# A change to a kernel

A Trainium2 kernel in raw Bass. Each change is traced through the code before it is run; then its result is given, and at the end why.

## The inputs

From the reference program:

~~~python
kernel_name = 'mk_metaformer_d1_conv_nhwc256_r4_9af472'
~~~

The reference program's inputs, by name, type and shape:

~~~text
x: float32 [2, 32, 32, 64]
L0_conv_W_prep: float32 [64, 1280]
L0_conv_b_prep: float32 [1280]
L0_conv_intrinsic: float32 [8, 15, 15, 65]
L0_conv_W_fin: float32 [256, 64]
L0_conv_b_fin: float32 [64]
L0_ffn_Wr: float32 [64, 8]
L0_ffn_br: float32 [8]
L0_ffn_ln_g: float32 [8, 64]
L0_ffn_ln_b: float32 [8, 64]
L0_ffn_W1: float32 [8, 64, 256]
L0_ffn_b1: float32 [8, 256]
L0_ffn_W2: float32 [8, 256, 64]
L0_ffn_b2: float32 [8, 64]
~~~

## The kernel

This version passes the check below. Parts that the changes do not touch are left out, as marked.

~~~python
# ... lines 1 to 3 stand in the diff
F32 = mybir.dt.float32
F32R = mybir.dt.float32r
I32 = mybir.dt.int32
BF16 = mybir.dt.bfloat16
ALU = mybir.AluOpType
ACT = mybir.ActivationFunctionType
AX = mybir.AxisListType
P = 128
C = 64
NH, HD = 8, 32
WH = 8
WT = WH * WH
NW = 32
NPAIR = NW // 2
NG = NPAIR // 4
TOK = NW * WT
SIDE = 2 * WH - 1
NREL = SIDE * SIDE
NE, HID = 8, 256
EPS_C, EPS_T, EPS_S = 1e-6, 1e-5, 1e-5
QN, Q, K_, KM, V = range(5)
LAG = 16
SLOT = 8
def make_plan():
# ... lines 28 to 38 left out
        plan += [(("n", 2 * m + r), 2 * (m % 2) + r, 1) for r in range(2)]
    plan += [(("v", 0), 6, 1), (("v", 1), 7, 1), (("score", 0), 0, 1), (("score", 1), 1, 1)]
    plan += [(("s", tile), 2 + tile % 4, 1) for tile in range(16)]
# ... lines 42 to 47 stand in the diff
        if t % 2 == 0:
# ... lines 49 to 72 stand in the diff
    fills, drains = [0] * 8, [0] * 8
    open_part = {}
    for use, bank, readers in make_plan():
        if readers == 0:
            if bank not in open_part:
                open_part[bank] = drains[bank]
            before[use] = (bank, open_part[bank])
            continue
        before[use] = (bank, open_part.pop(bank, drains[bank]))
# ... lines 82 to 84 left out
    with ExitStack() as ctx:
        sem = lambda name: ctx.enter_context(nc.semaphore(name))
        bank_filled = [sem(f"bank{b}_filled") for b in range(8)]
        bank_drained = [sem(f"bank{b}_drained") for b in range(8)]
        PS = [ctx.enter_context(nc.psum_tensor(f"PS{b}", [P, 512], F32)) for b in range(8)]
        def filled(*use):
            return bank_filled[at_fill[use][0]], at_fill[use][1]
        def drained(*use):
            return bank_drained[at_drain[use][0]], at_drain[use][1]
        base = 16640
        arena = ctx.enter_context(nc.sbuf_tensor("arena", [P, (229344 - base - 512) // 4], F32))
        cursor = [base]
        def sb(name, shape, dt=F32, at=None):
            size = 2 if dt == BF16 else 4
            for n in shape[1:]:
                size *= n
            size = -(-size // 32) * 32
            where = at if at is not None else cursor
            t = nc.alloc_sbuf_tensor_at(name, shape, dt, offset=where[0])
            where[0] += size
            return t
        XR = sb("XR", [P, NPAIR, C])
# ... lines 107 to 111 left out
        W1E = sb("W1E", [P, 4 * HID])
        IDN = sb("IDN", [P, P])
# ... lines 114 to 116 left out
        TRI = sb("TRI", [P, NE, NE], BF16)
# ... lines 118 to 120 left out
        B2 = sb("B2", [P, 4])
        LNG = sb("LNG", [P, NE])
        LNB = sb("LNB", [P, NE])
        BRB = sb("BRB", [P, NE])
        WRs = sb("WRs", [P, NE])
        WRR = sb("WRR", [P, 2, NE], F32R)
        MV = sb("MV", [P, NPAIR, 2])
        RZ = sb("RZ", [P, 3, NG, 4])
        NHALF = sb("NHALF", [P, 32])
# ... lines 130 to 135 stand in the diff
        SQ = sb("SQ", [P, NPAIR, 512])
        y_at = [cursor[0]]
        Y = sb("Y", [P, SLOT, 8, P])
        late = [cursor[0]]
        TMG = sb("TMG", [P, 16, 512])
        WS = sb("WS", [C, 1024], at=sq_at)
        WT_ = sb("WT_", [P, 4, 2, 2, C], at=sq_at)
        REL = sb("REL", [P, 2, 2, NREL], at=sq_at)
        RB = sb("RB", [P, NREL], at=sq_at)
        TAM = sb("TAM", [P, SLOT, SIDE, SIDE], at=sq_at)
        BPS = sb("BPS", [P, SLOT], at=sq_at)
        VE = sb("VE", [P, NPAIR], at=sq_at)
        RS = sb("RS", [P, NPAIR], at=sq_at)
        RA = sb("RA", [P, NPAIR], at=sq_at)
        BNX = sb("BNX", [P, NPAIR, 6], at=sq_at)
        WARM = sb("WARM", [P, 1], at=sq_at)
# ... lines 152 to 160 stand in the diff
        VA = sb("VA", [P, 4, 4, 2], at=late)
        VB = sb("VB", [P, 4, 4, 2], at=late)
        RSC = sb("RSC", [P, 4, 4, 2], at=late)
# ... lines 164 to 170 stand in the diff
        PR = sb("PR", [P, 4, NE], at=late)
        Z2 = sb("Z2", [P, 4, 2, C], at=late)
        CG = sb("CG", [P, 4, NE, NE], at=late)
        CE = sb("CE", [P, 4, NE, NE], BF16, at=late)
        cursor[0] = max(cursor[0], late[0])
        BV = [sb(f"BV{n}", [P, 2, 4, 2, HD + 1]) for n in range(4)]
        early, w_at = [cursor[0]], [cursor[0]]
        XN = sb("XN", [P, NPAIR, 2, C], at=early)
        TAN = sb("TAN", [P, SLOT, SIDE, SIDE], at=early)
        TNT = TMG
        W1H = sb("W1H", [P, NE * HID], F32R, at=w_at)
        X2 = sb("X2", [P, TOK], F32R, at=w_at)
        W1L = sb("W1L", [P, NE * HID], F32R, at=w_at)
# ... lines 184 to 193 stand in the diff
        wv_in = sem("wv_in")
        w1e_in = sem("w1e_in")
        lnb_in = sem("lnb_in")
# ... lines 197 to 213 left out
        mv_ready = sem("mv_ready")
        rz_ready = sem("rz_ready")
# ... lines 216 to 222 left out
        on_ready = sem("on_ready")
        wrh_ready = sem("wrh_ready")
        wrr_ready = sem("wrr_ready")
        z2_ready = sem("z2_ready")
        x2hi_ready = sem("x2hi_ready")
# ... lines 228 to 235 stand in the diff
        sqp_ready = sem("sqp_ready")
        w1h_ready = sem("w1h_ready")
        w1l_ready = sem("w1l_ready")
        gate_done = sem("gate_done")
# ... lines 240 to 242 left out
        def twice(x):
            return x.unsqueeze(1).to_broadcast([P, 2, C])
        block = ctx.enter_context(nc.Block())
        @block.sync
        def _(sp):
# ... lines 248 to 258 left out
            for dst, src in ((B2[:, :], b2), (LNG[0:C, :], ln_g), (LNG[C:P, :], ln_g),
# ... lines 260 to 262 left out
                sp.dma_start(dst, src).then_inc(small_in, 16)
            for d in range(2):
                sp.dma_start(W1R[d * C:d * C + C, :, :], W1).then_inc(w1r_in, 16)
            for tile in range(16):
                sp.wait_ge(*drained("m", tile))
                sp.dma_start(moved.rearrange("g n f -> n g f")[P * tile:P * tile + P, :, :],
                             TMG[:, tile, :].rearrange("p (g f) -> p g f", g=2)).then_inc(moved_out, 16)
            sp.wait_ge(moved_out, 16 * 16)
            rows = moved.rearrange("g (i w) f -> (g i) w f", w=NW)
# ... lines 272 to 296 stand in the diff
        def _(pool):
            n = [0]
            def step(ins):
                n[0] += 1
                ins.then_inc(pool_step, 1)
                pool.wait_ge(pool_step, n[0])
            step(pool.memset(IDN[:, :], 0.0))
            pool.affine_select(out=IDN[:, :], in_=IDN[:, :], compare_op=ALU.not_equal, fill=1.0, base=0,
                               pattern=[[-1, P]], channel_multiplier=1).then_inc(consts_ready, 1)
            G = nc.gpsimd
# ... lines 307 to 329 left out
            nc.gpsimd.tensor_tensor(XR[:, :, :], XR[:, :, :], BFB[:, :].unsqueeze(1).to_broadcast([P, NPAIR, C]),
                                    ALU.add).then_inc(xb_ready, 1)
            pool.wait_ge(xb_ready, 1)
            step(pool.memset(ONES2[:, :], 0.0))
            step(pool.memset(ONES2[0:C, 0:1], 1.0))
            step(pool.memset(ONES2[C:P, 1:2], 1.0))
# ... lines 336 to 341 stand in the diff
                step(G.tensor_scalar(XM[:, win], XM[:, win], 1.0 / WT, None, ALU.mult))
                G.tensor_tensor(XC[:, 512 * j:512 * j + 512].rearrange("p (w o) -> p w o", o=WT), XF[:, win, :],
                                XM[:, win].unsqueeze(2).to_broadcast([P, 8, WT]), ALU.subtract).then_inc(xc_ready, 1)
            for m, v in enumerate(BV):
                step(pool.memset(v[:, :, :, :, :], 0.0))
                step(pool.memset(v[0:C, :, :, 0, HD:HD + 1], 1.0))
                pool.memset(v[C:P, :, :, 1, HD:HD + 1], 1.0).then_inc(bv_zeroed, 1)
                pool.wait_ge(bv_zeroed, m + 1)
            pool.wait_ge(moved_in, N_MOVED)
            for k in range(4):
                tile = HOPS[k]
                part = SCN[:, :, :, :, 4 * tile:4 * tile + 4].rearrange("p t b h u -> p (t b) h u")
# ... lines 354 to 377 stand in the diff
            def begin(*use):
                bank, count = before[use]
                if count:
                    pe.wait_ge(bank_drained[bank], count)
# ... lines 382 to 399 stand in the diff
                warm(7)
                pe.wait_ge(wprep_in, 16)
                weight_products(6, SLOT).then_inc(km_ready, 1)
            def weight_bias(lo, hi):
                nc.tensor.matmul(PS[6][:, C * lo:C * hi], IDN[:, :], BPS[:, lo:hi].unsqueeze(2).to_broadcast([P, hi - lo, C]),
                                 start=True, stop=False)
            def weight_products(lo, hi):
# ... lines 407 to 413 stand in the diff
                    nc.tensor.matmul(PS[7][:, 0:P], IDN[:, :], IDN[:, :], start=True, stop=True)
            def table(kind):
                n = 0 if kind == "tn" else 1
                for g in range(2):
                    for h in range(4):
                        rows = slice(HD * h, HD * h + HD)
                        ps = begin(kind, h) if g == 0 else PS[before[(kind, h)][0]]
# ... lines 421 to 425 left out
                    for h in range(4 if n == 0 else 0):
                        rows = slice(HD * h, HD * h + 2)
                        ps = PS[before[(kind, h)][0]]
# ... lines 429 to 510 left out
            for j in (0, 1, 3, 2):
# ... lines 512 to 515 left out
                ps = begin("xt", j)
                for n in range(4):
# ... lines 518 to 525 stand in the diff
                pe.wait_ge(*drained("xt", j))
            for m in range(8):
                pattern("m", m)
                if m == 1:
                    pe.wait_ge(*drained("wt"))
# ... lines 531 to 589 left out
            for t in range(LAG + 4 * NG + 2):
                for use, _, _ in pe_steps(t):
                    kind, a = use[0], use[1]
# ... lines 593 to 595 left out
                    elif kind == "score":
                        if a % 2 == 0:
                            scores(a)
                    elif kind == "b1":
# ... lines 600 to 606 stand in the diff
                        weighted(a)
                    elif kind == "ss":
# ... lines 609 to 611 left out
                    elif kind == "st":
                        pe.wait_ge(*drained("ss", a))
                        ps = begin("st", a)
# ... lines 615 to 617 left out
                    elif kind == "on":
                        half = use[2]
                        pe.wait_ge(on_ready, 4 * a + 2 * half + 2)
                        ps = begin("on", a, half)
# ... lines 622 to 639 left out
                    elif kind == "lg":
# ... lines 641 to 643 left out
                        ps = begin("lg", a)
                        for q in range(4):
                            lo = (4 * a + q) * P
# ... lines 647 to 649 left out
                    elif kind == "x2":
                        pe.wait_ge(z2_ready, a + 1)
                        ps = begin("x2", a)
                        for q in range(4):
                            m = nc.tensor.transpose(ps[:, q * P:q * P + P],
                                                    Z2[:, q, :, :].rearrange("p d c -> p (d c)"), IDN[:, :])
                        end(m, "x2", a)
# ... lines 657 to 664 stand in the diff
                            pe.wait_ge(w1l_ready, NE)
                        if a % 16 == 0:
                            pe.wait_ge(*drained("x2", a // 16))
# ... lines 668 to 670 left out
                    elif kind == "out":
                        last = a == NG - 1
                        pe.wait_ge(gate_done, 3 * a + (2 if last else 3))
                        ps = begin("out", a)
# ... lines 675 to 709 left out
        def _(act):
# ... lines 711 to 793 left out
            def hidden_act(n):
                u, r = divmod(n, 4)
                ep = u % 4
                c, d = divmod(r, 2)
                col = 2 * (2 * ep + d) + c
                act.wait_ge(*filled("h", n))
                if n >= 8:
                    act.wait_ge(*filled("e", u - 2))
# ... lines 802 to 815 stand in the diff
                        if half == 0 and j >= 1:
# ... lines 817 to 827 stand in the diff
                        value_copies(tv)
                if 1 <= t <= NPAIR:
                    a = t - 1
                    if a >= 8:
                        act.wait_ge(on_ready, a - 7)
                    act.wait_ge(*filled("o", a))
                    A(OR[:, a % 8, :, :, :].rearrange("p h w d -> p (h w d)"), PS[2 + a % 2][:, 0:264],
                      ACT.Copy).then_inc(bank_drained[2 + a % 2], 1)
                if 5 <= t and (t - 5) % 4 == 0 and (t - 5) // 4 < NG:
# ... lines 837 to 841 left out
                    A(SSB[:, :], PS[b][:, :], ACT.Copy).then_inc(bank_drained[b], 1)
# ... lines 843 to 845 left out
                if t < NPAIR and t % 2 == 0:
                    act.wait_ge(*drained("score", t))
                    A(SQ[:, t, :], SR[t % 3][:, :], ACT.Square).then_inc(sq_ready, 1)
                u = t - LAG
# ... lines 850 to 863 stand in the diff
            def step(ins):
                n[0] += 1
                ins.then_inc(dve_step, 1)
                dve.wait_ge(dve_step, n[0])
            V_ = nc.vector
            def moments(xin, j):
                for q in range(4):
                    last = V_.bn_stats(BNS[:, q, :], xin[:, q, :])
                step(last)
                for q in range(4):
                    last = V_.bn_aggr(MV[:, 4 * j + q, :], BNS[:, q, :])
                return last
            for j in range(NG):
                dve.wait_ge(x_in[j], 16)
                for q in range(4 * j, 4 * j + 4):
                    last = V_.bn_stats(BNX[:, q, :], XR[:, q, :])
# ... lines 880 to 927 left out
            for tile in range(16):
# ... lines 929 to 931 left out
                dve.wait_ge(*filled("s", tile))
                part = SCN[:, :, :, :, 4 * tile:4 * tile + 4].rearrange("p t b h u -> p (t b) h u")
                V_.tensor_tensor(part, PS[b][:, :].rearrange("p (h u w) -> p w h u", h=4, u=4), part,
                                 ALU.add).then_inc(bank_drained[b], 1)
            dve.wait_ge(*drained("s", 12))
            dve.wait_ge(*drained("s", 13))
            dve.wait_ge(*drained("s", 14))
# ... lines 939 to 952 stand in the diff
                    sums = OR[:, q0:q0 + 4, :, :, HD].rearrange("p q h w -> p q (h w)")
                    step(V_.scalar_tensor_tensor(out=VA[:, :, :, :].rearrange("p q h w -> p q (h w)"), in0=sums,
                                                 scalar=-1.0 / WT, in1=sums, op0=ALU.mult, op1=ALU.mult))
                    dve.wait_ge(*filled("st", j))
                    b = before[("st", j)][0]
# ... lines 958 to 992 stand in the diff
                        dve.wait_ge(sqp_ready if t % 2 == 0 else sq_ready, (t - 3) // 2 + 1)
                    dve.wait_ge(*filled("score", t))
                    V_.tensor_tensor(SR[t % 3][:, :].rearrange("p (h b o) -> p h b o", h=4, b=2),
# ... lines 996 to 1091 stand in the diff
    from concourse.bass_utils import run_bass_kernel_spmd
    a = {k: np.asarray(v) for k, v in inputs.items()}
    rel = a["L0_conv_intrinsic"].reshape(2, 4, NREL, 1 + 2 * HD)
# ... lines 1095 to 1120 left out
~~~

## The check

Each version is built for the chip and then run in the instruction-level simulator with its race detector on. The run must end, and the outputs must be finite and agree with the reference within bounds. A version can fail by a data race, a semaphore race, a deadlock, NaN or inf, wrong values, a read of memory that it has not written, or a refusal by the build. The simulator fills memory that was never written with NaN and refuses most reads of bytes that still belong to an earlier tile.

## Change 1, to the kernel above

~~~diff
--- before.py
+++ after.py
@@ -1,3 +1,4 @@
+import math
 from contextlib import ExitStack
 import concourse.bass as bass
 from concourse import mybir
@@ -42,6 +43,8 @@
     for step in range(LAG + NG * 4 + 2):
         plan += [(u, b, r) for u, b, r in pe_steps(step)]
     return plan
+def at_step(j, lag):
+    return 4 * j + lag + (1 if j >= 2 and 7 <= lag < 16 else 0)
 def pe_steps(t):
     s = []
     if t < NPAIR:
@@ -49,24 +52,26 @@
             s += [(("score", t), 0, 1), (("score", t + 1), 1, 1)] if t else []
             if t + 2 < NPAIR:
                 s += [(("v", t + 2), 6, 1), (("v", t + 3), 7, 1)]
-        if t == 0:
-            s += [(("b1", r), 4 + r, 1) for r in range(2)]
     if 1 <= t <= NPAIR:
         s.append((("o", t - 1), 2 + (t - 1) % 2, 1))
+    if 1 <= t <= 4:
+        s += [(("b1", t - 1, r), 4 + r, 1 if t == 4 else 0) for r in range(2)]
     def late(lag, *uses):
-        j, r = divmod(t - lag, 4)
-        return [((use[0], j) + use[1:], bank, 1) for use, bank in uses] if r == 0 and 0 <= j < NG else []
+        return [((use[0], j) + use[1:], bank, 1) for j in range(NG) if t == at_step(j, lag) for use, bank in uses]
     u = t - LAG
     if u < 0:
         return s + late(5, (("ss",), 4)) + late(9, (("on", 0), 5), (("on", 1), 3)) + late(6, (("st",), 5)) \
-            + late(10, (("y",), 4)) + late(14, (("x2",), 6)) + late(15, (("lg",), 7))
-    s += late(5, (("ss",), 7))
+            + late(10, (("y",), 4)) + late(13, (("x2",), 6)) + late(14, (("lg",), 7))
+    s += late(5, (("ss",), 6))
     if u < 4 * NG:
         s += [(("h", 4 * u + k), k, 1) for k in range(4)]
     if 1 <= u <= 4 * NG:
-        s.append((("e", u - 1), 5 - (u - 1) % 2, 1))
-    return s + late(9, (("on", 0), 6), (("on", 1), 7)) + late(14, (("x2",), 6)) + late(10, (("y",), 7)) \
-        + late(6, (("st",), 6)) + late(15, (("lg",), 7)) + late(16, (("gt",), 6)) + late(LAG + 5, (("out",), 6))
+        s.append((("gb", u - 1), 7, 1))
+    s += late(9, (("on", 0), 6))
+    if 1 <= u <= 4 * NG:
+        s.append((("e", u - 1), 4 + (u - 1) % 2, 1))
+    return s + late(9, (("on", 1), 7)) + late(13, (("x2",), 6)) + late(10, (("y",), 6)) \
+        + late(6, (("st",), 6)) + late(14, (("lg",), 7)) + late(16, (("gt",), 6)) + late(LAG + 5, (("out",), 6))
 def metaformer_kernel(nc, x, W_prep, b_prep, rel, rel0, W_fin, b_fin, Wr, br, ln_g, ln_b, W1, b1,
                       W2, b2, out):
     before, at_fill, at_drain = {}, {}, {}
@@ -130,6 +135,9 @@
         BNS = sb("BNS", [P, 4, 6])
         S2 = sb("S2", [P, 2])
         SEL = sb("SEL", [P, 2, P])
+        PICK = sb("PICK", [C, 4, P], F32R)
+        QM = sb("QM", [C, 4])
+        GH = sb("GH", [C, P], F32R)
         scn_at = [cursor[0]]
         SCN = sb("SCN", [P, NPAIR, 2, 4, WT])
         sq_at = [cursor[0]]
@@ -152,9 +160,10 @@
         NB = sb("NB", [P, NPAIR], at=sq_at)
         AT = sb("AT", [P, SLOT, C], at=sq_at)
         XM = sb("XM", [P, NW], at=sq_at)
+        PK = sb("PK", [C, 4, 2, C], at=sq_at)
         HOP = [sb(f"HOP{n}", [P, 512], at=sq_at) for n in range(2)]
         assert sq_at[0] <= y_at[0]
-        GB = nc.alloc_sbuf_tensor_at("GB", [P, 2, 4, 512], F32, offset=scn_at[0])
+        BD = [nc.alloc_sbuf_tensor_at(f"BD{n}", [C, 4, P], F32R, offset=scn_at[0] + 2048 * n) for n in range(2)]
         OR = sb("OR", [P, 8, 4, 2, HD + 1], at=late)
         ON = sb("ON", [P, 4, 2, 4, HD], at=late)
         ONT = sb("ONT", [P, 4, 2, P], at=late)
@@ -164,7 +173,7 @@
         PX = sb("PX", [P, 4, NE], at=late)
         M1 = sb("M1", [P, 4], at=late)
         AR = sb("AR", [P, 4, NE], at=late)
-        PG = [sb(f"PG{n}", [P, NE, 4], at=late) for n in range(2)]
+        PG = [sb(f"PG{n}", [P, 2, NE, 4], at=late) for n in range(2)]
         SR = [sb(f"SR{n}", [P, 512], at=late) for n in range(3)]
         SSB = sb("SSB", [P, 512], at=late)
         LG = sb("LG", [P, 4, NE], at=late)
@@ -184,10 +193,9 @@
         W1R = sb("W1R", [P, NE, HID], at=w_at)
         assert max(early[0], w_at[0]) <= 229344 - 512, (early, w_at)
         HR = [sb(f"HR{n}", [P, 512], at=y_at) for n in range(8)]
-        GT = [sb(f"GT{n}", [4 * NE, P], at=y_at) for n in range(2)]
+        GB = [sb(f"GB{n}", [P, 512], at=y_at) for n in range(2)]
         AC = [sb(f"AC{n}", [P, 512], at=y_at) for n in range(2)]
         GM = sb("GM", [P, 512], at=y_at)
-        gates = nc.dram_tensor("gates", [NG, 4, 2, 512], F32).ap()
         moved = nc.dram_tensor("moved", [2, WT * NW, 256], F32).ap()
         x_in = [sem(f"x_in{j}") for j in range(NG)]
         wprep_in = sem("wprep_in")
@@ -228,8 +236,9 @@
         arg_ready = sem("arg_ready")
         tanh_ready = sem("tanh_ready")
         gates_ready = sem("gates_ready")
-        gt_out = sem("gt_out")
-        gates_in = [sem(f"gates_in{ep}") for ep in range(4)]
+        pick_ready = sem("pick_ready")
+        gh_ready = sem("gh_ready")
+        bd_ready = sem("bd_ready")
         km_ready = sem("km_ready")
         xm_ready = sem("xm_ready")
         xc_ready = sem("xc_ready")
@@ -272,25 +281,9 @@
             for k in range(NPAIR // 2):
                 sp.dma_start(SCN[:, 2 * k:2 * k + 2, :, :, :].rearrange("p t b h o -> p (t b h o)"),
                              rows[:, 4 * k:4 * k + 4, :].rearrange("p w f -> p (w f)")).then_inc(moved_in, 16)
-            def send_gates(j):
-                sp.wait_ge(*drained("gt", j))
-                if j >= 2:
-                    sp.wait_ge(*drained("e", 4 * j - 5))
-                sp.dma_start(gates[j].rearrange("a d (q n) -> (a d q) n", q=4), GT[j % 2][:, :]).then_inc(gt_out, 16)
-                sp.wait_ge(gt_out, 16 * (j + 1))
-                for ep in range(4):
-                    if j:
-                        sp.wait_ge(gates_in[ep], 16 * j)
-                    sp.dma_start(GB[:, j % 2, ep, :],
-                                 gates[j, ep].unsqueeze(1).to_broadcast([2, C, 512])).then_inc(gates_in[ep], 16)
-            def send_result(j):
+            for j in range(NG):
                 sp.wait_ge(*drained("out", j))
                 sp.dma_start(out[:, 4 * j:4 * j + 4, :], XR[:, 4 * j:4 * j + 4, :]).then_inc(result_out, 16)
-            send_gates(0)
-            for j in range(1, NG):
-                send_gates(j)
-                send_result(j - 1)
-            send_result(NG - 1)
             sp.wait_ge(result_out, 16 * NG)
         HOPS = (1, 4, 7, 10)
         @block.gpsimd
@@ -336,6 +329,13 @@
             step(pool.memset(TRI[:, :, :], 1.0))
             pool.affine_select(out=TRI[:, :, :], in_=TRI[:, :, :], compare_op=ALU.is_gt, fill=0.0, base=0,
                                pattern=[[1, NE], [-1, NE]], channel_multiplier=0).then_inc(consts_ready, 1)
+            step(pool.memset(PK[:, :, :, :], 1.0))
+            step(pool.affine_select(out=PK[0:HD, :, :, :], in_=PK[0:HD, :, :, :], compare_op=ALU.is_gt, fill=0.0,
+                                    base=1, pattern=[[-8, 4], [-4, 2], [0, C]], channel_multiplier=1))
+            step(pool.affine_select(out=PK[0:HD, :, :, :], in_=PK[0:HD, :, :, :], compare_op=ALU.is_gt, fill=0.0,
+                                    base=4, pattern=[[8, 4], [4, 2], [0, C]], channel_multiplier=-1))
+            pool.tensor_copy(PK[HD:C, :, :, :], PK[0:HD, :, :, :]).then_inc(pick_ready, 1)
+            pool.wait_ge(pick_ready, 1)
             for j in range(NG):
                 win = slice(8 * j, 8 * j + 8)
                 pool.wait_ge(xm_ready, j + 1)
@@ -354,24 +354,23 @@
                 pool.wait_ge(*drained("s", tile))
                 G.tensor_tensor(part, HOP[k % 2][:, :].rearrange("p (h u w) -> p w h u", h=4, u=4), part,
                                 ALU.add).then_inc(hop_added, 1)
-            for t in range(NPAIR + 8):
+            for t in range(NPAIR + 9):
                 if t < NPAIR and t % 2:
                     pool.wait_ge(*drained("score", t))
                     G.tensor_tensor(SQ[:, t, :], SR[t % 3][:, :], SR[t % 3][:, :], ALU.mult).then_inc(sqp_ready, 1)
-                j, r = divmod(t - 11, 4)
-                if r == 0 and 0 <= j < NG:
+                for j in range(NG):
+                    if t != at_step(j, 11):
+                        continue
                     pool.wait_ge(mv_ready, j + 1)
-                    v, r1, r2 = MV[:, 4 * j:4 * j + 4, 1], RZ[:, 0, j, :], RZ[:, 1, j, :]
+                    v, r12, r1 = MV[:, 4 * j:4 * j + 4, 1], RZ[:, 0, j, :], RZ[:, 1, j, :]
                     work = RZ[:, 2, j, :]
-                    step(G.tensor_scalar(work, v, EPS_T, None, ALU.add))
-                    step(G.tensor_tensor(r1, work, NHALF[:, 0:4], ALU.pow))
-                    step(G.tensor_tensor(work, r1, r1, ALU.mult))
-                    step(G.tensor_tensor(work, work, v, ALU.mult))
-                    step(G.tensor_scalar(work, work, EPS_T, None, ALU.add))
-                    step(G.tensor_tensor(r2, work, NHALF[:, 0:4], ALU.pow))
-                    G.tensor_tensor(r1, r1, r2, ALU.mult).then_inc(rz_ready, 1)
+                    step(G.tensor_scalar(work, v, 1.0 + EPS_T, EPS_T * EPS_T, ALU.mult, ALU.add))
+                    G.tensor_tensor(r12, work, NHALF[:, 0:4], ALU.pow).then_inc(rz_ready, 1)
                     pool.wait_ge(rz_ready, 2 * j + 1)
-                    G.tensor_tensor(work, work, r2, ALU.mult).then_inc(rz_ready, 1)
+                    step(G.tensor_tensor(work, work, r12, ALU.mult))
+                    step(G.tensor_scalar(r1, v, EPS_T, None, ALU.add))
+                    step(G.tensor_tensor(r1, r1, NHALF[:, 0:4], ALU.pow))
+                    G.tensor_tensor(work, work, r1, ALU.mult).then_inc(rz_ready, 1)
                     pool.wait_ge(rz_ready, 2 * j + 2)
         @block.tensor
         def _(pe):
@@ -382,18 +381,16 @@
                 return PS[bank]
             def end(ins, *use):
                 ins.then_inc(bank_filled[at_fill[use][0]], 1)
-            def shift_bias():
-                begin("b1", 0)
-                begin("b1", 1)
-                for e in range(4):
-                    for c in range(2):
-                        for r in range(2):
-                            rows = slice(C * r, C * r + C)
-                            m = nc.tensor.matmul(PS[4 + r][:, 2 * e + c:2 * e + c + 1],
-                                                 W1E[rows, e * HID + c * P:e * HID + c * P + P],
-                                                 LNB[rows, 4 * r + e:4 * r + e + 1], start=True, stop=True)
-                            if (e, c) == (3, 1):
-                                end(m, "b1", r)
+            def shift_bias(e, r):
+                rows = slice(C * r, C * r + C)
+                if e == 0:
+                    begin("b1", 0, r)
+                for c in range(2):
+                    m = nc.tensor.matmul(PS[4 + r][:, 2 * e + c:2 * e + c + 1],
+                                         W1E[rows, e * HID + c * P:e * HID + c * P + P],
+                                         LNB[rows, 4 * r + e:4 * r + e + 1], start=True, stop=True)
+                if e == 3:
+                    end(m, "b1", 3, r)
             def weights():
                 begin("wt")
                 weight_bias(6, SLOT)
@@ -407,7 +404,7 @@
                 ps = PS[6]
                 for n_ in range(lo, hi):
                     m = nc.tensor.matmul(ps[:, n_ * C:n_ * C + C], WS[:, n_ * P:n_ * P + P], CEN[0:C, 0:C],
-                                         start=False, stop=(n_ == hi - 1))
+                                         start=False, stop=(n_ in (5, 7)))
                 return m
             def warm(times):
                 for _ in range(times):
@@ -518,8 +515,10 @@
                     m = nc.tensor.transpose(ps[:, n * P:n * P + P],
                                             XN[:, 4 * j + n, :, :].rearrange("p d c -> p (d c)"), IDN[:, :])
                 end(m, "xt", j)
-            weight_bias(0, 6)
-            end(weight_products(0, 6), "wt")
+                if j == 1:
+                    weight_bias(0, 6)
+                    weight_products(0, 2)
+            end(weight_products(2, 6), "wt")
             for h in range(4):
                 pe.wait_ge(*drained("tm", h))
             for j in range(NG):
@@ -600,7 +599,7 @@
                         if a == 0:
                             pe.wait_ge(w1e_in, 32)
                             pe.wait_ge(lnb_in, 32)
-                            shift_bias()
+                        shift_bias(a, use[2])
                     elif kind == "o":
                         if a < 4:
                             pe.wait_ge(bv_zeroed, a + 1)
@@ -657,8 +656,17 @@
                     elif kind == "gt":
                         pe.wait_ge(gates_ready, a + 1)
                         ps = begin("gt", a)
-                        end(nc.tensor.transpose(ps[0:4 * NE, 0:P], PG[a % 2][:, :, :].rearrange("p e q -> p (e q)"),
+                        end(nc.tensor.transpose(ps[0:C, 0:P], PG[a % 2][:, :, :, :].rearrange("p k e q -> p (k e q)"),
                                                 IDN[:, :]), "gt", a)
+                    elif kind == "gb":
+                        if a == 0:
+                            pe.wait_ge(pick_ready, 2)
+                        if a % 4 == 0:
+                            pe.wait_ge(bd_ready, a // 4 + 1)
+                        ps = begin("gb", a)
+                        end(nc.tensor.matmul(ps[:, :], PICK[:, a % 4, :],
+                                             BD[(a // 4) % 2][:, :, :].rearrange("k q n -> k (q n)"), start=True, stop=True),
+                            "gb", a)
                     elif kind == "h":
                         if a == 0:
                             pe.wait_ge(w1h_ready, NE)
@@ -802,14 +810,15 @@
                 b = n % 4
                 A(HR[n % 8][:, :], PS[b][:, :], ACT.Gelu, bias=B1P[:, col:col + 1]).then_inc(bank_drained[b], 1)
             def high_half(t):
-                j, r = divmod(t - 14, 4)
-                if r == 0 and 0 <= j < NG:
-                    act.wait_ge(*filled("x2", j))
-                    b = before[("x2", j)][0]
-                    A(X2[:, 512 * j:512 * j + 512], PS[b][:, :], ACT.Copy).then_inc(x2hi_ready, 1)
+                for j in range(NG):
+                    if t == at_step(j, 13):
+                        act.wait_ge(*filled("x2", j))
+                        b = before[("x2", j)][0]
+                        A(X2[:, 512 * j:512 * j + 512], PS[b][:, :], ACT.Copy).then_inc(x2hi_ready, 1)
             def output_transposed(t):
-                j, r = divmod(t - 9, 4)
-                if r == 0 and 0 <= j < NG:
+                for j in range(NG):
+                    if t != at_step(j, 9):
+                        continue
                     for half in range(2):
                         act.wait_ge(*filled("on", j, half))
                         b = before[("on", j, half)][0]
@@ -817,11 +826,15 @@
                             act.wait_ge(*filled("y", j - 1))
                         A(ONT[:, 2 * half:2 * half + 2, :, :].rearrange("p q g o -> p (q g o)"), PS[b][:, :],
                           ACT.Copy).then_inc(bank_drained[b], 1)
-            def router_tanh(t):
-                j, r = divmod(t - 16, 4)
-                if r == 0 and 0 <= j < NG:
-                    act.wait_ge(arg_ready, j + 1)
-                    A(PX[:, :, :], AR[:, :, :], ACT.Tanh).then_inc(tanh_ready, 1)
+            def router_tanh(j):
+                act.wait_ge(arg_ready, j + 1)
+                A(PX[:, :, :], AR[:, :, :], ACT.Tanh).then_inc(tanh_ready, 1)
+            def gates_high(j):
+                if j >= 1:
+                    act.wait_ge(bd_ready, j)
+                b = before[("gt", j)][0]
+                act.wait_ge(*filled("gt", j))
+                A(GH[:, :], PS[b][0:C, 0:P], ACT.Copy).then_inc(gh_ready, 1)
             for t in range(LAG + 4 * NG + 1):
                 if t < NPAIR:
                     for tv in range(t + 2, min(t + 4, NPAIR)) if t % 2 == 0 else ():
@@ -850,14 +863,22 @@
                 if 0 <= u < 4 * NG:
                     if u == 0:
                         act.wait_ge(*filled("score", NPAIR - 1))
-                        act.wait_ge(*drained("b1", 0))
-                        act.wait_ge(*drained("b1", 1))
+                        act.wait_ge(*drained("b1", 3, 0))
+                        act.wait_ge(*drained("b1", 3, 1))
                     for n in range(4 * u, 4 * u + 4):
                         hidden_act(n)
+                if u % 4 == 0 and 0 <= u < 4 * NG:
+                    router_tanh(u // 4)
+                if 1 <= u <= 4 * NG:
+                    if u >= 3:
+                        act.wait_ge(*drained("e", u - 3))
+                    act.wait_ge(*filled("gb", u - 1))
+                    A(GB[(u - 1) % 2][:, :], PS[7][:, :], ACT.Copy).then_inc(bank_drained[7], 1)
                 if t >= LAG:
                     output_transposed(t)
-                    router_tanh(t)
                     high_half(t)
+                if u % 4 == 0 and 0 <= u < 4 * NG:
+                    gates_high(u // 4)
         @block.vector
         def _(dve):
             n = [0]
@@ -939,14 +960,17 @@
             dve.wait_ge(*drained("s", 15))
             dve.wait_ge(hop_added, 4)
             def inverse_root(y, v, work):
-                step(V_.tensor_scalar(y.bitcast(I32), v.bitcast(I32), -0.5, float(0x5F3759DF), ALU.mult, ALU.add))
+                guess = 0x5F3759DF + 0.5 * math.log2(WT - 1) * 2.0 ** 23
+                step(V_.tensor_scalar(y.bitcast(I32), v.bitcast(I32), -0.5, guess, ALU.mult, ALU.add))
                 for _ in range(3):
-                    step(V_.scalar_tensor_tensor(out=work, in0=y, scalar=-0.5, in1=y, op0=ALU.mult, op1=ALU.mult))
+                    step(V_.scalar_tensor_tensor(out=work, in0=y, scalar=-0.5 / (WT - 1), in1=y, op0=ALU.mult,
+                                                 op1=ALU.mult))
                     step(V_.tensor_tensor(work, work, v, ALU.mult))
                     step(V_.scalar_tensor_tensor(out=y, in0=work, scalar=1.5, in1=y, op0=ALU.add, op1=ALU.mult))
             def score_variance(t):
-                j, r = divmod(t - 7, 4)
-                if r == 0 and 0 <= j < NG:
+                for j in range(NG):
+                    if t != at_step(j, 7):
+                        continue
                     q0 = (4 * j) % 8
                     flat = lambda m: m[:, :, :, :].rearrange("p q h g -> p (q h g)")
                     dve.wait_ge(*drained("o", 4 * j + 3))
@@ -958,35 +982,127 @@
                     ss = PS[b][:, :].rearrange("p (h q r) -> p q h r", h=4, q=4)[:, :, :, 0:2]
                     V_.tensor_tensor(VB[:, :, :, :], ss, VA[:, :, :, :], ALU.add).then_inc(bank_drained[b], 1)
                     dve.wait_ge(*drained("st", j))
-                    step(V_.tensor_scalar(flat(VB), flat(VB), 0.0, 1.0 / (WT - 1), ALU.max, ALU.mult))
-                    step(V_.tensor_scalar(flat(VB), flat(VB), EPS_S, None, ALU.add))
+                    step(V_.tensor_scalar(flat(VB), flat(VB), 0.0, EPS_S * (WT - 1), ALU.max, ALU.add))
                     inverse_root(flat(RSC), flat(VB), flat(VA))
-            for t in range(LAG + 4 * NG + 3):
+            def logits(j):
+                dve.wait_ge(*filled("lg", j))
+                b = before[("lg", j)][0]
+                parts = PS[b][:, 0:64].rearrange("p (q k e) -> p q k e", q=4, k=2)
+                step(V_.tensor_copy(LG[:, :, :], parts[:, :, 0, :]))
+                V_.tensor_tensor(LG[:, :, :], LG[:, :, :], parts[:, :, 1, :], ALU.add)\
+                    .then_inc(bank_drained[b], 1)
+                dve.wait_ge(*drained("lg", j))
+                dve.wait_ge(rz_ready, 2 * j + 2)
+                step(V_.tensor_tensor(LG[:, :, :], LG[:, :, :],
+                                      RZ[:, 2, j, :].unsqueeze(2).to_broadcast([P, 4, NE]), ALU.mult))
+                step(V_.tensor_tensor(LG[:, :, :], LG[:, :, :],
+                                      BRB[:, :].unsqueeze(1).to_broadcast([P, 4, NE]), ALU.add))
+                step(V_.tensor_reduce(M1[:, :], LG[:, :, :], AX.X, ALU.max))
+                step(V_.tensor_tensor(LG[:, :, :], LG[:, :, :], M1[:, :].unsqueeze(2).to_broadcast([P, 4, NE]),
+                                      ALU.subtract))
+            def router(j):
+                other = LG[:, :, :].unsqueeze(2).to_broadcast([P, 4, NE, NE])
+                own = LG[:, :, :].unsqueeze(3).to_broadcast([P, 4, NE, NE])
+                flat = lambda m: m[:, :, :, :].rearrange("p q e f -> p q (e f)")
+                step(V_.tensor_tensor(CG[:, :, :, :], other, own, ALU.subtract))
+                step(V_.scalar_tensor_tensor(out=flat(CE), in0=flat(CG), scalar=0.0,
+                                             in1=TRI[:, :, :].rearrange("p e f -> p (e f)").unsqueeze(1)
+                                             .to_broadcast([P, 4, NE * NE]),
+                                             op0=ALU.is_equal, op1=ALU.mult))
+                step(V_.scalar_tensor_tensor(out=flat(CG), in0=flat(CG), scalar=0.0, in1=flat(CE),
+                                             op0=ALU.is_gt, op1=ALU.add))
+                step(V_.tensor_reduce(PR[:, :, :], CG[:, :, :, :], AX.X, ALU.add))
+                step(V_.tensor_scalar(PR[:, :, :], PR[:, :, :], 1.5, 0.5, ALU.is_lt, ALU.mult))
+                step(V_.tensor_tensor(AR[:, :, :], PR[:, :, :], LG[:, :, :], ALU.mult))
+                step(V_.tensor_reduce(M1[:, :], AR[:, :, :], AX.X, ALU.add))
+                V_.tensor_tensor(AR[:, :, :], LG[:, :, :], M1[:, :].unsqueeze(2).to_broadcast([P, 4, NE]),
+                                 ALU.subtract).then_inc(arg_ready, 1)
+            def gate(u):
+                j, ep = divmod(u, 4)
+                if ep == 0 and j >= 2:
+                    dve.wait_ge(*filled("out", j - 2))
+                dve.wait_ge(*drained("gb", u))
+                dve.wait_ge(*filled("e", u))
+                if u >= 2:
+                    dve.wait_ge(gate_done, u - 1 - (u - 1) // 4)
+                b = 4 + u % 2
+                dst = AC[j % 2] if ep == 0 else GM
+                V_.scalar_tensor_tensor(out=dst[:, :], in0=PS[b][:, :], scalar=B2[:, ep:ep + 1],
+                                        in1=GB[u % 2][:, :], op0=ALU.add, op1=ALU.mult).then_inc(bank_drained[b], 1)
+                if ep and u < 4 * NG - 1:
+                    dve.wait_ge(*drained("e", u))
+                    V_.tensor_tensor(AC[j % 2][:, :], AC[j % 2][:, :], GM[:, :], ALU.add).then_inc(gate_done, 1)
+            def gates_turned(j):
+                if j >= 2:
+                    dve.wait_ge(*filled("gb", 4 * j - 5))
+                b = before[("gt", j)][0]
+                dve.wait_ge(gh_ready, j + 1)
+                lo = GH[HD:C, :]
+                V_.tensor_tensor(lo, PS[b][HD:C, 0:P], lo.bitcast(F32), ALU.subtract).then_inc(bank_drained[b], 1)
+                dve.wait_ge(*drained("gt", j))
+                V_.tensor_tensor(BD[j % 2][:, :, :], GH[:, :].bitcast(F32).unsqueeze(1).to_broadcast([C, 4, P]),
+                                 QM[:, :].unsqueeze(2).to_broadcast([C, 4, P]), ALU.mult).then_inc(bd_ready, 1)
+            def gate_pair(j):
+                dve.wait_ge(tanh_ready, j + 1)
+                if j >= 2:
+                    dve.wait_ge(*filled("gt", j - 2))
+                for copy_ in range(2):
+                    last = V_.scalar_tensor_tensor(out=PG[j % 2][:, copy_, :, :].rearrange("p e q -> p q e"),
+                                                   in0=PX[:, :, :], scalar=1.0, in1=PR[:, :, :], op0=ALU.add, op1=ALU.mult)
+                last.then_inc(gates_ready, 1)
+            def scaled_outputs(j):
+                q0 = (4 * j) % 8
+                if j >= 1:
+                    dve.wait_ge(*filled("on", j - 1, 0))
+                    dve.wait_ge(*filled("on", j - 1, 1))
+                for q in range(4):
+                    V_.tensor_tensor(ON[:, q, :, :, :].rearrange("p w h d -> p h w d"),
+                                     OR[:, q0 + q, :, :, 0:HD],
+                                     RSC[:, q, :, :].unsqueeze(3).to_broadcast([P, 4, 2, HD]),
+                                     ALU.mult).then_inc(on_ready, 1)
+            def residual(j):
+                x1 = XR[:, 4 * j:4 * j + 4, :]
+                dve.wait_ge(*filled("y", j))
+                b = before[("y", j)][0]
+                V_.tensor_tensor(x1, PS[b][:, 0:256].rearrange("p (q c) -> p q c", q=4), x1,
+                                 ALU.add).then_inc(bank_drained[b], 1)
+                dve.wait_ge(*drained("y", j))
+                moments(x1, j).then_inc(mv_ready, 1)
+            def tokens_normalised(j):
+                dve.wait_ge(rz_ready, 2 * j + 1)
+                if j >= 1:
+                    dve.wait_ge(*filled("x2", j - 1))
+                for q in range(4):
+                    n_ = 4 * j + q
+                    last = V_.scalar_tensor_tensor(out=Z2[:, q, :, :], in0=twice(XR[:, n_, :]), scalar=MV[:, n_, 0:1],
+                                                   in1=RZ[:, 0, j, q:q + 1].unsqueeze(2).to_broadcast([P, 2, C]),
+                                                   op0=ALU.subtract, op1=ALU.mult)
+                last.then_inc(z2_ready, 1)
+            def low_half(j):
+                dve.wait_ge(x2hi_ready, j + 1)
+                lo = X2[C:P, 512 * j:512 * j + 512]
+                b = before[("x2", j)][0]
+                V_.tensor_tensor(lo, PS[b][C:P, :], lo.bitcast(F32), ALU.subtract).then_inc(bank_drained[b], 1)
+            def result(j):
+                y = XR[:, 4 * j:4 * j + 4, :]
+                dve.wait_ge(*filled("out", j))
+                b = before[("out", j)][0]
+                parts = PS[b][:, :].rearrange("p (q d c) -> p q d c", q=4, d=2)
+                step(V_.tensor_tensor(y, parts[:, :, 0, :], y, ALU.add))
+                V_.tensor_tensor(y, parts[:, :, 1, :], y, ALU.add).then_inc(bank_drained[b], 1)
+            step(V_.tensor_reduce(QM[:, :], IDN[0:C, 0:C].rearrange("p (m q) -> p q m", q=4), AX.X, ALU.add))
+            dve.wait_ge(pick_ready, 1)
+            V_.tensor_copy(PICK[:, :, :], PK[:, :, :, :].rearrange("p e d c -> p e (d c)")).then_inc(pick_ready, 1)
+            for t in range(LAG + 4 * NG + 6):
+                u = t - LAG - 1
+                if u % 4 == 0 and 0 <= u < 4 * NG:
+                    gates_turned(u // 4)
                 u = t - LAG - 2
                 if 0 <= u < 4 * NG:
-                    j, ep = divmod(u, 4)
-                    if ep == 0 and j >= 2:
-                        dve.wait_ge(*filled("out", j - 2))
-                    dve.wait_ge(gates_in[ep], 16 * (j + 1))
-                    dve.wait_ge(*filled("e", u))
-                    if u >= 2:
-                        dve.wait_ge(gate_done, u - 1 - (u - 1) // 4)
-                    b = 5 - u % 2
-                    dst = AC[j % 2] if ep == 0 else GM
-                    ins = V_.scalar_tensor_tensor(out=dst[:, :], in0=PS[b][:, :], scalar=B2[:, ep:ep + 1],
-                                                  in1=GB[:, j % 2, ep, :], op0=ALU.add, op1=ALU.mult)
-                    ins.then_inc(bank_drained[b], 1)
-                    if ep and u < 4 * NG - 1:
-                        dve.wait_ge(*drained("e", u))
-                        V_.tensor_tensor(AC[j % 2][:, :], AC[j % 2][:, :], GM[:, :], ALU.add).then_inc(gate_done, 1)
-                j, r = divmod(t - LAG - 6, 4)
-                if r == 0 and 0 <= j < NG:
-                    y = XR[:, 4 * j:4 * j + 4, :]
-                    dve.wait_ge(*filled("out", j))
-                    b = before[("out", j)][0]
-                    parts = PS[b][:, :].rearrange("p (q d c) -> p q d c", q=4, d=2)
-                    step(V_.tensor_tensor(y, parts[:, :, 0, :], y, ALU.add))
-                    V_.tensor_tensor(y, parts[:, :, 1, :], y, ALU.add).then_inc(bank_drained[b], 1)
+                    gate(u)
+                for j in range(NG):
+                    if t == 4 * j + LAG + 6:
+                        result(j)
                 if t < NPAIR:
                     if t >= 3:
                         dve.wait_ge(*filled("o", t - 3))
@@ -996,96 +1112,33 @@
                                      PS[t % 2][:, :].rearrange("p (h b o) -> p h b o", h=4, b=2),
                                      SCN[:, t, :, :, :].rearrange("p b h o -> p h b o"),
                                      ALU.add).then_inc(bank_drained[t % 2], 1)
-                score_variance(t)
-                if t == 1:
+                if t == 4:
                     dve.wait_ge(b1_in, 16)
                     for r in range(2):
-                        dve.wait_ge(*filled("b1", r))
+                        dve.wait_ge(*filled("b1", 3, r))
                         V_.tensor_tensor(B1P[:, 8 * r:8 * r + 8], PS[4 + r][:, 0:8], B1[:, 8 * r:8 * r + 8],
                                          ALU.add).then_inc(bank_drained[4 + r], 1)
-                j, r = divmod(t - 8, 4)
-                if r == 0 and 0 <= j < NG:
-                    q0 = (4 * j) % 8
-                    if j >= 1:
-                        dve.wait_ge(*filled("on", j - 1, 0))
-                        dve.wait_ge(*filled("on", j - 1, 1))
-                    for q in range(4):
-                        V_.tensor_tensor(ON[:, q, :, :, :].rearrange("p w h d -> p h w d"),
-                                         OR[:, q0 + q, :, :, 0:HD],
-                                         RSC[:, q, :, :].unsqueeze(3).to_broadcast([P, 4, 2, HD]),
-                                         ALU.mult).then_inc(on_ready, 1)
-                j, r = divmod(t - 11, 4)
-                if r == 0 and 0 <= j < NG:
-                    x1 = XR[:, 4 * j:4 * j + 4, :]
-                    dve.wait_ge(*filled("y", j))
-                    b = before[("y", j)][0]
-                    V_.tensor_tensor(x1, PS[b][:, 0:256].rearrange("p (q c) -> p q c", q=4), x1,
-                                     ALU.add).then_inc(bank_drained[b], 1)
-                    dve.wait_ge(*drained("y", j))
-                    moments(x1, j).then_inc(mv_ready, 1)
-                j, r = divmod(t - 16, 4)
-                if r == 0 and 0 <= j < NG:
-                    dve.wait_ge(tanh_ready, j + 1)
-                    if j >= 2:
-                        dve.wait_ge(*filled("gt", j - 2))
-                        dve.wait_ge(gt_out, 16 * (j - 1))
-                    V_.scalar_tensor_tensor(out=PG[j % 2][:, :, :].rearrange("p e q -> p q e"), in0=PX[:, :, :],
-                                            scalar=1.0, in1=PR[:, :, :], op0=ALU.add,
-                                            op1=ALU.mult).then_inc(gates_ready, 1)
-                    b = before[("gt", j)][0]
-                    dve.wait_ge(*filled("gt", j))
-                    V_.tensor_copy(GT[j % 2][:, :], PS[b][0:4 * NE, 0:P]).then_inc(bank_drained[b], 1)
-                j, r = divmod(t - 13, 4)
-                if r == 0 and 0 <= j < NG:
-                    dve.wait_ge(rz_ready, 2 * j + 1)
-                    if j >= 1:
-                        dve.wait_ge(*filled("x2", j - 1))
-                    for q in range(4):
-                        n_ = 4 * j + q
-                        last = V_.scalar_tensor_tensor(out=Z2[:, q, :, :], in0=twice(XR[:, n_, :]),
-                                                       scalar=MV[:, n_, 0:1],
-                                                       in1=RZ[:, 0, j, q:q + 1].unsqueeze(2).to_broadcast([P, 2, C]),
-                                                       op0=ALU.subtract, op1=ALU.mult)
-                    last.then_inc(z2_ready, 1)
-                j, r = divmod(t - 14, 4)
-                if r == 0 and 0 <= j < NG:
-                    dve.wait_ge(x2hi_ready, j + 1)
-                    lo = X2[C:P, 512 * j:512 * j + 512]
-                    b = before[("x2", j)][0]
-                    V_.tensor_tensor(lo, PS[b][C:P, :], lo.bitcast(F32), ALU.subtract).then_inc(bank_drained[b], 1)
-                j, r = divmod(t - 15, 4)
-                if r == 0 and 0 <= j < NG:
-                    dve.wait_ge(*filled("lg", j))
-                    b = before[("lg", j)][0]
-                    parts = PS[b][:, 0:64].rearrange("p (q k e) -> p q k e", q=4, k=2)
-                    step(V_.tensor_copy(LG[:, :, :], parts[:, :, 0, :]))
-                    V_.tensor_tensor(LG[:, :, :], LG[:, :, :], parts[:, :, 1, :], ALU.add)\
-                        .then_inc(bank_drained[b], 1)
-                    dve.wait_ge(*drained("lg", j))
-                    dve.wait_ge(rz_ready, 2 * j + 2)
-                    step(V_.tensor_tensor(LG[:, :, :], LG[:, :, :],
-                                          RZ[:, 2, j, :].unsqueeze(2).to_broadcast([P, 4, NE]), ALU.mult))
-                    step(V_.tensor_tensor(LG[:, :, :], LG[:, :, :],
-                                          BRB[:, :].unsqueeze(1).to_broadcast([P, 4, NE]), ALU.add))
-                    step(V_.tensor_reduce(M1[:, :], LG[:, :, :], AX.X, ALU.max))
-                    step(V_.tensor_tensor(LG[:, :, :], LG[:, :, :], M1[:, :].unsqueeze(2).to_broadcast([P, 4, NE]),
-                                          ALU.subtract))
-                    other = LG[:, :, :].unsqueeze(2).to_broadcast([P, 4, NE, NE])
-                    own = LG[:, :, :].unsqueeze(3).to_broadcast([P, 4, NE, NE])
-                    flat = lambda m: m[:, :, :, :].rearrange("p q e f -> p q (e f)")
-                    step(V_.tensor_tensor(CG[:, :, :, :], other, own, ALU.subtract))
-                    step(V_.scalar_tensor_tensor(out=flat(CE), in0=flat(CG), scalar=0.0,
-                                                 in1=TRI[:, :, :].rearrange("p e f -> p (e f)").unsqueeze(1)
-                                                 .to_broadcast([P, 4, NE * NE]),
-                                                 op0=ALU.is_equal, op1=ALU.mult))
-                    step(V_.scalar_tensor_tensor(out=flat(CG), in0=flat(CG), scalar=0.0, in1=flat(CE),
-                                                 op0=ALU.is_gt, op1=ALU.add))
-                    step(V_.tensor_reduce(PR[:, :, :], CG[:, :, :, :], AX.X, ALU.add))
-                    step(V_.tensor_scalar(PR[:, :, :], PR[:, :, :], 1.5, 0.5, ALU.is_lt, ALU.mult))
-                    step(V_.tensor_tensor(AR[:, :, :], PR[:, :, :], LG[:, :, :], ALU.mult))
-                    step(V_.tensor_reduce(M1[:, :], AR[:, :, :], AX.X, ALU.add))
-                    V_.tensor_tensor(AR[:, :, :], LG[:, :, :], M1[:, :].unsqueeze(2).to_broadcast([P, 4, NE]),
-                                     ALU.subtract).then_inc(arg_ready, 1)
+                for j in range(NG):
+                    if t == 4 * j + LAG:
+                        gate_pair(j)
+                for j in range(NG):
+                    if t == at_step(j, 13):
+                        low_half(j)
+                    if t == at_step(j, 11):
+                        residual(j)
+                    if t == at_step(j, 12):
+                        tokens_normalised(j)
+                for j in range(NG):
+                    if t == at_step(j, 14):
+                        logits(j)
+                        if j >= 2:
+                            router(j)
+                    if j < 2 and t == 4 * j + 15:
+                        router(j)
+                score_variance(t)
+                for j in range(NG):
+                    if t == at_step(j, 8):
+                        scaled_outputs(j)
 def kernel(**inputs):
     import numpy as np
     import concourse.bacc as bacc
~~~

### Trace

1. Diff by hunk.
   - `at_step` is new. It adds 1 for j >= 2 when 7 <= lag < 16.
   - `pe_steps`: `b1` is spread over t=1..4 on banks 4 and 5. `x2`/`lg` move to lags 13/14. For u >= 0, `ss`, `on0`, `y`, `st`, `x2`, `gt`, `out` use bank 6, `gb`, `on1`, `lg` use bank 7, and `e` uses banks 4/5.
   - Buffers: PICK, QM, GH, PK, BD (over SCN), GB (in the Y region) and a wider PG. The DRAM `gates` and GT go.
   - Semaphores: `pick_ready`, `gh_ready`, `bd_ready` replace `gt_out`, `gates_in`.
   - Sync: `send_gates` is removed and only the result stores stay.
   - Pool: PK is built and the RZ formula is rewritten.
   - PE: split `shift_bias`, weight products moved into the `xt` loop, new `gb` matmul.
   - ACT: `router_tanh`, `gates_high`, GB copy.
   - DVE: `inverse_root` constants, per-step functions and a new order of calls.

2. Space of the sq region, in bytes: WS 4096, WT_ 4096, REL 3616, RB 928, TAM 7200, BPS 32, VE/RS/RA 192, BNX 384, WARM 32, NB 64, AT 2048, XM 128, PK 2048, HOP 4096. The sum is 28960, below the 32768 of SQ, so `assert sq_at[0] <= y_at[0]` holds. The Y region takes HR 16384 + GB 4096 + AC 4096 + GM 2048 = 26624 of 32768. The cursor grows by 2592 bytes (PICK 2048, QM 32, GH 512). The full total cannot be formed because allocations are left out.

3. PK over SQ: its offset 22816..24864 touches SQ tiles 11 and 12. Could those be written before PICK has been copied? The writers wait on `drained("score", 11)` and `drained("score", 12)`, which come from DVE instructions long after the PICK copy, with `step` waits between. This closes.

4. Gate algebra. PK keeps p with 8ep+4d <= p < 8ep+4d+4, which is row 4e+q for e=2ep+d. QM[p,q] is 1 where p%4 == q, because it sums IDN over m. BD[k,(q n)] = GH[k,n]*QM[k,q], so `gb` yields the gate of expert 2ep+d, high part plus low part. Shapes are lhsT [64,128], rhs [64,512], out [128,512], one bank. The values come out right.

5. RZ. Old r1*r2 is ((v+e)(r1²v+e))^-1/2 = (v(1+e)+e²)^-1/2, which is the new r12. The other output is sqrt(r1²v+e) in both forms. `inverse_root` works on 63 times the old variance, with -0.5/63 in the step and half log2(63) in the exponent guess, so it agrees too. Pool runs t to 24, and at_step(3,11) = 24, so the last group is reached.

6. Reuse of the gate buffers. GH is rewritten by ACT after `act.wait_ge(bd_ready, j)`. BD[j%2] waits on `filled("gb", 4*j - 5)`, the last reader two groups back. GB[(u-1)%2] waits on `drained("e", u - 3)`, the reader of that slot. PG waits on `filled("gt", j - 2)`. Each removed `gates_in`/`gt_out` wait has a counterpart.

7. Moved `weight_bias(0, 6)`: it opens a write in bank 6 earlier, after `xt` j=1. Its order with the reader of columns 6 and 7, released by `km_ready`, depends on lines left out. It is not decided here.

8. `b1`: banks 4 and 5 fill over t=1..4 and are read by DVE at t=4. `ss` 0 takes bank 4 at t=5, through `begin`. No other bank 4 or 5 use falls between. Closed.

9. Bank 6 once u >= 0, built from `late` with at_step:
   - t=16: `gt` 0.
   - t=17: `ss` 3 (12+5), then `x2` 1 (4+13).
   - t=18: `on0` 2 (8+9+1), then `st` 3 (12+6; lag 6 is below 7, so no shift).
   - t=19: `y` 2 (8+10+1).
   The drains at t=16 to 18 are checked first. `gt` 0 is drained by `gates_turned(0)` at DVE t=17, `ss` 3 by the ACT copy at t=17, `x2` 1 by `low_half(1)` at t=17, and `on0` 2 by `output_transposed` at t=18. None waits on a later PE use.

10. Who drains `st` 3, and when? Only `score_variance`: `V_.tensor_tensor(VB..., ss, VA..., ALU.add).then_inc(bank_drained[b], 1)`, guarded by `if t != at_step(j, 7)`. For j=3 that is 12+7+1 = 20. So `st` 3 is filled at PE step 18, but its bank is released only in DVE step 20.

11. `y` 2 is the next bank 6 use after `st` 3 in the plan, so `before[("y", 2)]` counts the `st` 3 drain, and `begin` does `pe.wait_ge(bank_drained[bank], count)`. The body of the `y` branch is left out, but every printed branch enters its bank through `begin`. PE therefore stops in step 19 until DVE reaches `score_variance(20)`.

12. Can DVE get there? In the t=20 iteration `score_variance(t)` stands near the end. Ahead of it:
    - `gate_pair(1)`, because 4*1+16 = 20, waits `tanh_ready` 2. ACT gives that in `router_tanh(1)` at u=4, after `hidden_act(16..19)`, whose `filled("h", 16)` comes from PE step 20, beyond the stopped `y` 2.
    - `residual(2)`, because at_step(2,11) = 20, does `dve.wait_ge(*filled("y", 2))`, which is the very matmul PE holds back.
    Both waits lie before the only release, so the cycle is PE `y` 2 → DVE `score_variance(3)` → DVE `residual(2)` → PE `y` 2.

13. Does the version before the change have the same cycle? There `y` 2 is at t=18 and `st` 3 at t=18, with `y` listed ahead of `st` in the returned plan. `score_variance(3)` ran at t=19, ahead of the t=19 residual. So `y` never waited for `st` 3. The shift of lags 7 to 15 without lag 6 moved `y` 2 behind `st` 3, and the new DVE order put the drain last.

14. Is it specific to j=3? `st` 2 is at t=14 on bank 5 (u < 0), is drained at t=16, and bank 5 is next used by `e` 1 at t=18. No cycle there. One instance is enough, and no data-dependent branch avoids it.

15. Forecast. The value paths and the new buffers hold where printed. The early bank 6 bias write is only undecided. The wait cycle at PE step 19 is certain on every schedule, since each engine keeps its own order. PE, DVE and ACT are expected to stop there, and the run should end as a deadlock.

Verdict before the run: it deadlocks (chance of passing: 4 in 100).

### Result

The version deadlocked.

~~~text
DeadlockException: Deadlock detected!
simulate(): machine quiescent with 58 timeline(s) still parked — deadlock:
  core 0 I-1492: parked on SemWait { wait: SyncWait { sync_type: semaphore, id: 114, ant_name: Some("bank6_drained"), wait_mode: sem_ge_imm, wait_value: Some(21), wait_reg: None }, receive_overhead_ns: 29 }
  core 0 I-211: parked on SemWait { wait: SyncWait { sync_type: semaphore, id: 114, ant_name: Some("bank6_drained"), wait_mode: sem_ge_imm, wait_value: Some(24), wait_reg: None }, receive_overhead_ns: 0 }
  core 0 I-2220: parked on SemWait { wait: SyncWait { sync_type: semaphore, id: 100, ant_name: Some("bank0_filled"), wait_mode: sem_ge_imm, wait_value: Some(23), wait_reg: None }, receive_overhead_ns: 4 }
[cut]
~~~

## Trying a fix

Steps 10 to 12 found this fault. I-1492, parked on bank6_drained at 21, fits PE's `y` 2 awaiting the `st` 3 drain; counting on, I-211's 24 is `out` 0 on the sync engine. I-2220 is likely ACT at `h` 16. The message is cut.

~~~diff
--- before.py
+++ after.py
@@ -45,5 +45,5 @@
     return plan
 def at_step(j, lag):
-    return 4 * j + lag + (1 if j >= 2 and 7 <= lag < 16 else 0)
+    return 4 * j + lag + (1 if j >= 2 and 8 <= lag < 16 else 0)
 def pe_steps(t):
     s = []
~~~

Only `score_variance` uses lag 7. Group 3 now drains `st` 3 in DVE step 19, before `gate_pair(1)` and `residual(2)` in step 20, so `y` 2 can enter. Group 2 drains in step 15, after `st` 2 at 14. Recounted through `out` 3 at step 33, banks 6 and 7 show no second cycle. No buffer grows. The early bank 6 weight bias and left-out waits remain the risk. Chance of passing: 85 in 100.

The patched version passed the check.

The run confirms that the lag-7 boundary removes the deadlock; the patched version was not run on a chip. This is a cure: DVE now drains `st` 3 before the waits that need it. It gives up the one-step delay of `score_variance` for groups 2 and 3. Calling `score_variance(t)` ahead of the `gate_pair` loop is another place to mend, untested. I-2220's owner was guessed.

## Why change 1 failed

A release must not stand behind waits that need it. The rule comes from the code: each engine keeps its own order, and `begin` holds PE until the bank is drained.

Before the change, `y` used bank 7 from step 16 on while `st` used bank 6, and `score_variance` ran in step 19, ahead of that step's residual.

A chip would hang too, since each engine has its own instruction stream and they meet only through semaphores, as the Trainium skill's overview, "Trainium Architecture — The Big Picture", states.

The trace in hindsight. The forecast was right, and by the real cause: steps 10 to 12 decided it. Step 13 is right that `y` 2 never waited for `st` 3 in the earlier version, but it leaves out the banks. In that version `y` and `st` were in different banks from t=16 on, so `y` 2 would not have waited for `st` 3 in either order. The change also moved `y` to bank 6, which the shift alone does not account for.

Step 12 closes the ring through `residual(2)`; DVE meets `gate_pair(1)` first, which the same step also names.

Step 11 inferred the left-out `y` branch; the wait on `bank6_drained` supports it. Step 7 left the early bank 6 bias write undecided for lack of lines; the patched version keeps that code and passes.

To carry over. When a change shifts pipeline steps by lag or regroups PSUM banks, find for each bank the next use after each fill, and check that the drain stands ahead of every wait on the draining engine that needs that next use, directly or through a third engine.
